# A change to a kernel

A Trainium2 kernel in raw Bass. Each change is traced through the code before it is run; then its result is given, and at the end why.

## The inputs

From the reference program:

~~~python
kernel_name = 'mk_sandwich_d1_jaxref_r4_6e304d'
~~~

The reference program's inputs, by name, type and shape:

~~~text
L0_attn_x: float32 [8, 1024, 256]
L0_attn_norm_w: float32 [256]
L0_attn_in_proj_w: float32 [256, 1024]
L0_attn_conv_w: float32 [512, 1, 4]
L0_attn_conv_b: float32 [512]
L0_attn_A_log: float32 [512, 16]
L0_attn_D: float32 [512]
L0_attn_x_proj_w: float32 [512, 33]
L0_attn_dt_proj_w: float32 [1, 512]
L0_attn_dt_proj_b: float32 [512]
L0_attn_out_proj_w: float32 [512, 256]
L0_ffn_gate_weight: float32 [16, 256]
L0_ffn_e_bias: float32 [16]
L0_ffn_gate_proj: float32 [16, 128, 256]
L0_ffn_up_proj: float32 [16, 128, 256]
L0_ffn_down_proj: float32 [16, 256, 128]
~~~

## The kernel

This version passes the check below. Parts that the changes do not touch are left out, as marked.

~~~python
from contextlib import ExitStack
import numpy as np
import concourse.bass as bass
from concourse import mybir
F32 = mybir.dt.float32
I32 = mybir.dt.int32
ALU = mybir.AluOpType
ACT = mybir.ActivationFunctionType
AX = mybir.AxisListType
P = 128
BATCH, SEQ, DM = 8, 1024, 256
DI, NS, TAPS = 512, 16, 4
NE, NG, DE, TOPK, TOPG = 16, 4, 128, 4, 2
CH = 256
TB = CH // P
KM = DM // P
MT = DI // P
NCH = SEQ // CH
NTILE = BATCH * MT
SG = 4
CB = P // SG
NSIG = NS // SG
NBETA = P // CB
UNITS = NSIG * NBETA
NA, NH, NTH = 2, 6, 3
SLOT = [0, 1, 2, 3, 4, 5, 0, 1, 2, 3, 0, 1, 4, 5, 2, 3]
POOL_BETAS = (1, 3)
PAIRS = NE // 2
STEPS = TB * PAIRS
TH = [n % NTH for n in range(STEPS - 1)] + [1]
HIST = TAPS - 1
# ... lines 32 to 43 stand in the diff
    for a, b in zip(cuts, cuts[1:]):
        out.append((a, b, {p: f <= a < f + NTILE for p, f in PARTS.items()}))
    return out
def rsqrt_names(tag):
    return [f"{tag}_half", f"{tag}_guess"] + [f"{tag}_{s}{n}" for n in range(3) for s in ("a", "b", "y")]
TICK = {}
def settle(eng):
    if eng is TICK.get("engine"):
        eng.sem_inc(TICK["sem"], 1)
class Steps:
    def __init__(self, sem, names):
        self.sem, self.names, self.per, self.at = sem, names, len(names), 0
        assert len(set(names)) == len(names)
    def credit(self, eng):
        eng.sem_inc(self.sem, self.per)
    def done(self, ins, name):
        assert self.names[self.at % self.per] == name, (name, self.names[self.at % self.per])
        self.at += 1
        ins.then_inc(self.sem, 1)
    def wait(self, eng, it, name):
        eng.wait_ge(self.sem, it * self.per + (self.per + self.names.index(name) + 1))
        settle(eng)
# ... lines 66 to 70 left out
class Moves:
    def __init__(self, sem, n=1):
        self.sem, self.per = sem, 16 * n
    def credit(self, eng):
        eng.sem_inc(self.sem, self.per)
    def add(self, ins):
        ins.then_inc(self.sem, 16)
    def wait(self, eng, it):
        eng.wait_ge(self.sem, it * self.per + 2 * self.per)
        settle(eng)
def sandwich_kernel(nc, x, w_in, w_out, w_gu, w_dn, w_x, w_rt, cols, alog, ebias, consts, sel_dt, keep, out):
    with ExitStack() as ctx:
        def sb(name, shape, dt=F32):
            return ctx.enter_context(nc.sbuf_tensor(name, shape, dt))
        def pb(name):
            return ctx.enter_context(nc.psum_tensor(name, [P, 512], F32))
        def sem(name):
            return ctx.enter_context(nc.semaphore(name))
        def scratch(name, shape):
            return nc.dram_tensor(name, shape, F32, kind="Internal").ap()
        dt_d = scratch("dt_d", (BATCH * DI, SEQ))
        dx_d = scratch("dx_d", (BATCH * DI, SEQ))
        xc_d = scratch("xc_d", (BATCH * DI, SEQ))
# ... lines 94 to 100 stand in the diff
        def chunk(t, b, j):
            return t.rearrange("(b m p) (j t) -> b j p m t", m=MT, p=P, j=NCH)[b, j]
        def tile_of(t, i):
            return t.rearrange("(i p) t -> i p t", p=P)[i]
# ... lines 105 to 121 left out
        before = Cst[:, P + CB:P + CB + NE * NE]
        before_g = Cst[:, P + CB + NE * NE:P + CB + NE * NE + NG * NG]
        xin = sb("xin", [P, TB, DM])
        fx = sb("fx", [P, 2 * TB * DM])
        xT = fx[:, TB * DM:].rearrange("p (q t) -> p q t", q=KM)
        low = fx[:, :].rearrange("p (m t) -> p m t", m=MT)
# ... lines 128 to 135 stand in the diff
        f_st = sb("f_st", [P, TB, 6])
        f_mv = sb("f_mv", [P, TB, 2])
        f_w = sb("f_w", [P, 3, 2 * TB])
        mark = sb("mark", [P, 1])
# ... lines 140 to 148 left out
        rn = sb("rn", [P, TB, DM])
        x1 = fx[:, 0:TB * DM].rearrange("p (b h) -> p b h", b=TB)
# ... lines 151 to 154 left out
        R = rn[:, :, :].rearrange("p b h -> p (b h)")[:, 0:12 * TB * NE].rearrange("p (k e) -> p k e", k=12)
        assert MT * CH == 2 * TB * NE * NE
        RR = y2[:, :, :].rearrange("p (k m) t -> p k (m t)", k=2)
        comb = sb("comb", [P, TB * NE])
# ... lines 159 to 163 left out
        x1m = sb("x1m", [P, TB, DM])
        z_st = sb("z_st", [P, TB, 6])
        z_mv = sb("z_mv", [P, TB, 2])
        z_w = sb("z_w", [P, 3, TB])
# ... lines 168 to 175 stand in the diff
        f_act = Steps(sem("f_act"), ["xT", "e0", "e1", "e2", "e3", "silu_z", "silu_x", "xd"]
                      + [f"{k}{m}" for m in range(MT) for k in ("abs", "relu")] + ["exp", "ln"])
        s_act = Steps(sem("s_act"), ["ad"] + [f"dA{n}" for n in range(UNITS)])
        s_u = Steps(sem("s_u"), [f"u{n}" for n in range(UNITS) if n % NBETA not in POOL_BETAS])
        s_up = Steps(sem("s_up"), [f"u{n}" for n in range(UNITS) if n % NBETA in POOL_BETAS])
        s_sc = Steps(sem("s_sc"), [f"h{n}" for n in range(UNITS)])
        s_hc = Steps(sem("s_hc"), [f"c{n}" for n in range(UNITS)])
        s_pe = Steps(sem("s_pe"), [f"y{s}" for s in range(NSIG)])
        y_dve = Steps(sem("y_dve"), ["skip0", "skip1"])
# ... lines 185 to 191 stand in the diff
        m_in = Steps(sem("m_in"), ["x2m", "cm"])
        m_pe_g = Steps(sem("m_pe_g"), [f"g{n}" for n in range(STEPS)])
        m_pe_t = Steps(sem("m_pe_t"), [f"t{n}" for n in range(STEPS)])
        m_pe_d = Steps(sem("m_pe_d"), [f"d{n}" for n in range(STEPS)])
        m_th = Steps(sem("m_th"), [f"th{n}" for n in range(STEPS)])
        m_aT = Steps(sem("m_aT"), [f"aT{n}" for n in range(STEPS)])
        m_my = Steps(sem("m_my"), [f"my{b}" for b in range(TB)])
        m_dve = Steps(sem("m_dve"), [s for n in range(STEPS) for s in (f"a{n}", f"e{n}", f"f{n}")])
# ... lines 200 to 210 stand in the diff
        block = ctx.enter_context(nc.Block())
        early = [(ADall, alog), (Cst, consts), (Cols, cols), (Win, w_in), (Wx, w_x), (SelDt, sel_dt)]
        late = [(Wout, w_out), (Wrt, w_rt), (Ebias, ebias), (Wgu, w_gu), (Wdn, w_dn)]
# ... lines 214 to 221 stand in the diff
                    sp.dma_start(t[tuple(slice(None) for _ in src.shape)], src).then_inc(done, 16)
            load_weights(early, ld_w)
            def load_tile(i, betas=range(NBETA)):
                for beta in betas:
                    rows = slice(beta * CB, (beta + 1) * CB)
                    s_act.wait(sp, i - 1, f"dA{UNITS - NBETA + beta}")
                    ld_dt[beta].add(sp.dma_start(dtr[:, beta, :], tile_of(dt_d, i)[rows, :].partition_broadcast(SG)))
                    of_u(beta).wait(sp, i - 1, f"u{UNITS - NBETA + beta}")
                    ld_dt[beta].add(sp.dma_start(dxr[:, beta, :], tile_of(dx_d, i)[rows, :].partition_broadcast(SG)))
            def load_bc(b, sigmas=range(NSIG)):
                last = b * NCH - 1
                for s in sigmas:
                    end = (s + 1) * NBETA - 1
                    for k, t in enumerate((Bb, Cb)):
                        if k == 0:
                            for steps in (s_u, s_up):
                                steps.wait(sp, last, [u for u in steps.names if int(u[1:]) <= end][-1])
                        else:
                            s_hc.wait(sp, last, f"c{end}")
                        src = bc_d.rearrange("(b k s g) t -> b k s g t", b=BATCH, k=2, g=SG)[b, k, s]
# ... lines 242 to 263 stand in the diff
                if on["P"]:
                    if on["Y"]:
                        st_y.wait(sp, i - FIRST_Y)
                    p_dve.wait(sp, cp - 1, "comb")
                    ld_y2.add(sp.dma_start(y2[:, :, :], chunk(y_d, b - 1, j)))
# ... lines 269 to 311 stand in the diff
                    if j1 > j0:
                        whole(b, j0, j1, on)
                    body(b, j1, on, -1 < b < BATCH - 1, True)
                elif j1 - j0 == 1:
# ... lines 316 to 319 left out
            parts_at = lambda i: next(on for a, e, on in segments() if a <= i < e)
            segs = segments()
            def row(b):
                j = 0
                while j < NCH:
                    i = b * NCH + j
                    seg = next(((a, e, on) for a, e, on in segs if a <= i < e), None)
                    if seg is None:
                        return
                    a, e, on = seg
# ... lines 330 to 355 stand in the diff
                if a == FIRST_P:
                    eng.wait_ge(ld_w2, 16 * len(late))
# ... lines 358 to 365 stand in the diff
                s.credit(pe)
            pe.wait_ge(ld_w, 16 * len(early))
            pe.wait_ge(w_dve, 1)
            def body(k, on, base=0):
                i = k + base
                cf, cp, cm_, cz = i - FIRST_F, i - FIRST_P, i - FIRST_M, i - FIRST_Z
                def gate_up(n):
                    if n == 0:
                        m_in.wait(pe, cm_, "x2m")
                    g = GU[n % 2]
                    m_dve.wait(pe, cm_ if n >= 2 else cm_ - 1, f"f{(n - 2) % STEPS}")
# ... lines 377 to 381 left out
                def turn(c, n):
                    m_dve.wait(pe, c, f"f{n}")
                    m_aT.wait(pe, c if n >= 1 else c - 1, f"aT{(n - 1) % STEPS}")
# ... lines 385 to 397 left out
                def add_states(tile, s):
                    if s == 0:
                        y_dve.wait(pe, tile - 1, "skip1")
                    s_hc.wait(pe, tile, f"c{(s + 1) * NBETA - 1}")
                    for h in range(2):
                        for beta in range(NBETA):
                            mm = pe.matmul(Y[h][beta * CB:(beta + 1) * CB, :], sel_y,
                                           hs[:, SLOT[s * NBETA + beta], h * 512:(h + 1) * 512],
# ... lines 406 to 412 stand in the diff
                            mm = pe.transpose(FB[:, q * CH + b * P:q * CH + (b + 1) * P],
                                              xin[:, b, q * P:(q + 1) * P], ident)
                    f_pe.done(mm, "tr")
                def f_in(r):
                    f_act.wait(pe, cf, "xT" if r == 0 else f"e{r - 1}")
                    for m in range(2):
                        for q in range(KM):
                            c0 = (2 * r + m) * P
                            mm = pe.matmul(FB[:, m * CH:(m + 1) * CH], Win[:, q, c0:c0 + P], xT[:, q, :],
                                           start=(q == 0), stop=(q == KM - 1))
                    f_pe.done(mm, f"ip{r}")
                def f_x():
                    f_act.wait(pe, cf, "silu_x")
# ... lines 426 to 429 left out
                def f_dt():
                    f_act.wait(pe, cf, "xd")
                    f_pe.done(pe.matmul(FB[:, CH:2 * CH], SelDt[:, :], xd[:, :], start=True, stop=True), "db")
                def p_out(b):
                    if b == 0:
                        ld_y2.wait(pe, cp)
                        p_act.wait(pe, cp - 1, "sig")
                    for m in range(MT):
                        mm = pe.matmul(PBK[:, b * DM:(b + 1) * DM], y2[:, m, b * P:(b + 1) * P], Wout[:, m, :],
                                       start=(m == 0), stop=(m == MT - 1))
                    p_pe.done(mm, f"op{b}")
                def p_turn():
                    p_dve.wait(pe, cp, "x21")
# ... lines 443 to 447 left out
                def p_route():
                    p_act.wait(pe, cp, "x2T")
                    for b in range(TB):
                        for q in range(KM):
# ... lines 452 to 464 stand in the diff
                    for lag, step in ((2, turn), (3, down)):
                        if on["M"] and n >= lag:
                            step(cm_, n - lag)
                        if on["Z"] and n < lag:
                            step(cz, n - lag + STEPS)
                    if on["Y"] and n == 0:
# ... lines 471 to 477 stand in the diff
        def _(act):
            for s in (f_act, s_act, p_act, m_in, m_th, m_aT, m_my):
                s.credit(act)
            act.wait_ge(ld_w, 16 * len(early))
            act.activation(ADall[:, :, 0:UNITS], ADall[:, :, 0:UNITS], ACT.Exp).then_inc(w_act, 1)
            act.wait_ge(w_dve, 2)
            def body(k, on, base=0):
                i = k + base
                cf, cp, cm_, cz = i - FIRST_F, i - FIRST_P, i - FIRST_M, i - FIRST_Z
                def decay(n):
# ... lines 488 to 492 left out
                    if n < NBETA:
                        ld_dt[beta].wait(act, i)
                    s_sc.wait(act, i if n >= NA else i - 1, f"h{(n - NA) % UNITS}")
                    s_act.done(act.activation(dA[:, n % NA, :], dtr[:, beta, :], ACT.Exp, scale=Acur[:, n:n + 1]),
                               f"dA{n}")
                def tanh(n):
                    m_pe_g.wait(act, cm_, f"g{n}")
                    back, m = user_before(TH, n)
                    m_pe_t.wait(act, cm_ + back, f"t{m}")
                    m_th.done(act.activation(th[:, TH[n], :], GU[n % 2][:, 0:2 * DE], ACT.Tanh, scale=0.5), f"th{n}")
                def evac(c, n):
                    m_pe_t.wait(act, c, f"t{n}")
                    m_pe_d.wait(act, c if n >= 2 else c - 1, f"d{(n - 2) % STEPS}")
                    m_aT.done(act.activation(aT[:, n % 2, :], TR[:, 0:2 * DE], ACT.Copy), f"aT{n}")
                def evac_y(c, b):
                    m_pe_d.wait(act, c, f"d{(b + 1) * PAIRS - 1}")
                    z_dve.wait(act, c - 1, "o1")
                    m_my.done(act.activation(my[:, b, :], MY[:, b * DM:(b + 1) * DM], ACT.Copy), f"my{b}")
# ... lines 511 to 516 stand in the diff
                    src = FB[:, :].rearrange("p (m t) -> p m t", m=2)
                    if r < 2:
                        if r == 0:
                            f_dve.wait(act, cf - 1, "dx")
                            st_dt.wait(act, cf - 1)
# ... lines 522 to 528 stand in the diff
                    f_act.wait(act, cf, "e3")
                    f_act.done(act.activation(sz[:, :, :], sz[:, :, :], ACT.Silu), "silu_z")
                    f_dve.wait(act, cf, f"c3{MT - 1}")
                    f_act.done(act.activation(xc[:, :, :], xc[:, :, :], ACT.Silu), "silu_x")
                def f_xd():
                    f_pe.wait(act, cf, "xp")
                    st_xd.wait(act, cf - 1)
                    f_act.done(act.activation(xd[:, :], FB[0:2 * NS + 1, 0:CH], ACT.Copy), "xd")
                def f_sp():
                    f_pe.wait(act, cf, "db")
                    st_sz.wait(act, cf)
                    f_dve.wait(act, cf, "hist")
# ... lines 541 to 544 left out
                    f_act.wait(act, cf, f"abs{MT - 1}")
                    f_act.done(act.activation(sz[:, :, :], sz[:, :, :], ACT.Exp, scale=-1.0), "exp")
                def f_ln():
                    f_dve.wait(act, cf, "lost")
                    f_act.done(act.activation(sz[:, :, :], sz[:, :, :], ACT.Ln, bias=1.0), "ln")
                def p_x2T():
                    p_pe.wait(act, cp, "tr")
                    m_in.wait(act, cp - 1, "x2m")
                    p_act.done(act.activation(x2T[:, :, :], PBK[:, :].rearrange("p (q t) -> p q t", q=KM), ACT.Copy), "x2T")
                def p_sig():
                    p_pe.wait(act, cp, "rt")
                    p_dve.wait(act, cp - 1, "comb")
                    p_act.done(act.activation(R[:, 0, :], PBK[:, 0:TB * NE], ACT.Sigmoid), "sig")
                def take_x():
                    m_pe_g.wait(act, cm_ - 1, f"g{STEPS - 1}")
                    p_act.wait(act, cm_, "x2T")
                    m_in.done(act.activation(x2m[:, :, :], x2T[:, :, :], ACT.Copy), "x2m")
                def take_c():
                    m_dve.wait(act, cm_ - 1, f"f{STEPS - 1}")
                    p_dve.wait(act, cm_, "comb")
                    m_in.done(act.activation(cm[:, :], comb[:, :], ACT.Copy), "cm")
                for n in range(STEPS):
# ... lines 567 to 575 left out
                    if on["M"]:
# ... lines 577 to 579 left out
                        if n == PAIRS + 2:
                            evac_y(cm_, 0)
                    if on["Z"]:
                        if n < 2:
                            evac(cz, n - 2 + STEPS)
# ... lines 585 to 606 stand in the diff
        def _(pool):
            for s in (s_up, s_hc, y_pool, f_pool):
                s.credit(pool)
            def body(k, on, base=0):
                i = k + base
                cf = i - FIRST_F
                def inputs(n):
                    s, beta = divmod(n, NBETA)
                    if s == 0:
                        ld_dt[beta].wait(pool, i)
                    ld_bc[s].wait(pool, i // NCH)
                    back, m = user_before(SLOT, n)
                    s_pe.wait(pool, i + back, f"y{m // NBETA}")
                    s_up.done(pool.tensor_tensor(hs[:, SLOT[n], :], dxr[:, beta, :], Bb[:, s, :], ALU.mult), f"u{n}")
                for n in range(UNITS):
                    if on["S"]:
# ... lines 623 to 629 stand in the diff
                        y_dve.wait(pool, i - FIRST_Y, "skip1")
                        y_pool.done(pool.tensor_tensor(yt[:, :], yt[:, :], gt[:, :], ALU.mult), "gate")
                    if on["S"]:
                        s_sc.wait(pool, i, f"h{n}")
                        if n % NBETA == 0:
                            ld_bc[n // NBETA].wait(pool, i // NCH)
                        h = hs[:, SLOT[n], :]
                        s_hc.done(pool.tensor_tensor(h, h, Cb[:, n // NBETA, :], ALU.mult), f"c{n}")
# ... lines 638 to 644 stand in the diff
                ins = dve.tensor_scalar(Win[:, q, :], Win[:, q, :], norm_w[:, q:q + 1], None, ALU.mult)
            ins.then_inc(w_dve, 1)
            dve.wait_ge(w_act, 1)
            dve.tensor_scalar(ADall[:, :, 0:UNITS], ADall[:, :, 0:UNITS], -1.0, None, ALU.mult).then_inc(w_dve, 1)
            dve.memset(xb[:, :, :], 0.0).then_inc(w_dve, 1)
# ... lines 650 to 656 stand in the diff
                    steps.done(emit(), name)
                def rsqrt(steps, it, tag, w, after):
                    v, y, a = w[:, 0, :], w[:, 1, :], w[:, 2, :]
                    op(steps, it, f"{tag}_half", lambda: dve.tensor_scalar(
                        a.bitcast(I32), v.bitcast(I32), 1, None, ALU.logical_shift_right), after)
                    yield
                    op(steps, it, f"{tag}_guess", lambda: dve.tensor_scalar(
                        y.bitcast(I32), a.bitcast(I32), -1.0, RSQRT_MAGIC, ALU.mult, ALU.add), f"{tag}_half")
                    yield
                    last = f"{tag}_guess"
                    for n in range(3):
                        op(steps, it, f"{tag}_a{n}", lambda: dve.scalar_tensor_tensor(
                            out=a, in0=y, scalar=-0.5, in1=y, op0=ALU.mult, op1=ALU.mult), last)
                        yield
                        op(steps, it, f"{tag}_b{n}", lambda: dve.tensor_tensor(a, a, v, ALU.mult), f"{tag}_a{n}")
                        yield
                        op(steps, it, f"{tag}_y{n}", lambda: dve.scalar_tensor_tensor(
                            out=y, in0=a, scalar=1.5, in1=y, op0=ALU.add, op1=ALU.mult), f"{tag}_b{n}")
                        last = f"{tag}_y{n}"
                        yield
                def stats(steps, it, pre, src, st, mv, after):
                    for b in range(TB):
                        op(steps, it, f"{pre}bn{b}", lambda: dve.bn_stats(st[:, b, :], src[:, b, :]), *after)
                        yield
                    op(steps, it, f"{pre}both", lambda: dve.memset(mark[:, :], 0.0), f"{pre}bn1")
# ... lines 682 to 703 stand in the diff
                def part_f2():
                    st_dx.wait(dve, cf - 1)
                    f_act.wait(dve, cf, "e1")
                    for t in range(TAPS):
                        for m in range(MT):
                            src = xb[:, m, t:t + CH]
                            if t == 0:
                                op(f_dve, cf, f"c{t}{m}", lambda: dve.tensor_scalar(
                                    xc[:, m, :], src, conv_w[:, m, t:t + 1], conv_b[:, m:m + 1], ALU.mult, ALU.add))
                            else:
                                op(f_dve, cf, f"c{t}{m}", lambda: dve.scalar_tensor_tensor(
# ... lines 715 to 720 stand in the diff
                def part_f3():
                    f_act.wait(dve, cf, "exp")
                    if on["P"]:
                        st_x1.wait(dve, cp)
                        p_dve.wait(dve, cp, "x21")
                    op(f_dve, cf, "near", lambda: dve.tensor_scalar(low, sz[:, :, :], 1.0, -1.0, ALU.add, ALU.add))
# ... lines 727 to 732 stand in the diff
                    st_xc.wait(dve, cf)
                    f_pe.wait(dve, cf, "xp")
                    op(f_dve, cf, "dx", lambda: dve.tensor_tensor(xc[:, :, :], dt, xc[:, :, :], ALU.mult), "dt")
                    yield
                def inputs(n):
                    s, beta = divmod(n, NBETA)
                    if s == 0:
                        ld_dt[beta].wait(dve, i)
                    if beta == 0:
                        ld_bc[s].wait(dve, i // NCH)
                    back, m = user_before(SLOT, n)
                    s_pe.wait(dve, i + back, f"y{m // NBETA}")
                    s_u.done(dve.tensor_tensor(hs[:, SLOT[n], :], dxr[:, beta, :], Bb[:, s, :], ALU.mult), f"u{n}")
                def scan(n):
                    s_act.wait(dve, i, f"dA{n}")
                    of_u(n % NBETA).wait(dve, i, f"u{n}")
                    s_sc.done(dve.tensor_tensor_scan(hs[:, SLOT[n], :], dA[:, n % NA, :], hs[:, SLOT[n], :], 0.0,
                                                     ALU.mult, ALU.add), f"h{n}")
                def part_y():
                    s_pe.wait(dve, iy, f"y{NSIG - 1}")
                    ld_yt.wait(dve, iy)
                    for h in range(2):
                        op(y_dve, iy, f"skip{h}", lambda: dve.scalar_tensor_tensor(
                            out=yt[:, h * 512:(h + 1) * 512], in0=yt[:, h * 512:(h + 1) * 512],
# ... lines 757 to 766 stand in the diff
                    yield
                    yield from rsqrt(p_dve, cp, "r", p_w, "w1")
                    for b in range(TB):
                        op(p_dve, cp, f"o{b}", lambda: dve.tensor_scalar(
                            rn[:, b, :], rn[:, b, :], p_mv[:, b, 0:1], p_w[:, 1, b:b + 1], ALU.subtract, ALU.mult), "r_y2")
                        yield
                    op(p_dve, cp, "x1", lambda: dve.tensor_tensor(x1, rn[:, :, :], x1, ALU.add), "o1")
# ... lines 774 to 782 left out
                def part_p2():
                    p_act.wait(dve, cp, "sig")
# ... lines 785 to 831 left out
                    m_in.wait(dve, cp - 1, "cm")
                    op(p_dve, cp, "comb", lambda: dve.scalar_tensor_tensor(
                        out=comb[:, :].rearrange("p (b e) -> p b e", b=TB), in0=wv, scalar=0.5,
                        in1=wr.unsqueeze(2).broadcast_to([P, TB, NE]), op0=ALU.mult, op1=ALU.mult), "wr")
                    yield
                def expert(n):
                    b, p = divmod(n, PAIRS)
                    g = GU[n % 2]
                    m_th.wait(dve, cm_, f"th{n}")
# ... lines 841 to 844 left out
                    if n == 0:
                        m_in.wait(dve, cm_, "cm")
# ... lines 847 to 853 left out
                def part_z():
                    m_my.wait(dve, cz, f"my{TB - 1}")
                    ld_x1.wait(dve, cz)
                    yield from stats(z_dve, cz, "", my, z_st, z_mv, ())
                    op(z_dve, cz, "w1", lambda: dve.tensor_scalar(z_w[:, 0, :], z_mv[:, :, 1], LN_EPS, None, ALU.add), "ag1")
                    yield
                    yield from rsqrt(z_dve, cz, "r", z_w, "w1")
                    for b in range(TB):
                        op(z_dve, cz, f"o{b}", lambda: dve.tensor_scalar(
                            my[:, b, :], my[:, b, :], z_mv[:, b, 0:1], z_w[:, 1, b:b + 1], ALU.subtract, ALU.mult), "r_y2")
# ... lines 864 to 870 stand in the diff
                        for c in list(left):
                            if next(chains[c], "end") == "end":
                                del left[c]
# ... lines 874 to 898 left out
def kernel(**inputs):
# ... lines 900 to 911 left out
    before = (i_[None, :] < i_[:, None]).astype(np.float32).reshape(1, -1)
# ... lines 913 to 915 left out
    keep = np.ones((NCH, P, 1), np.float32)
    keep[NCH - 1] = 0.0
    arrays = dict(
# ... lines 919 to 932 left out
        keep=keep,
# ... lines 934 to 936 left out
    for name, a in arrays.items():
        a = np.ascontiguousarray(a)
        feed[f"in_{name}"] = a
        args.append(nc.dram_tensor(f"in_{name}", a.shape, mybir.dt.from_np(a.dtype), kind="ExternalInput").ap())
# ... lines 941 to 944 left out
~~~

## The check

Each version is built for the chip and then run in the instruction-level simulator with its race detector on. The run must end, and the outputs must be finite and agree with the reference within bounds. A version can fail by a data race, a semaphore race, a deadlock, NaN or inf, wrong values, a read of memory that it has not written, or a refusal by the build. The simulator fills memory that was never written with NaN and refuses most reads of bytes that still belong to an earlier tile.

## Change 1, to the kernel above

~~~diff
--- before.py
+++ after.py
@@ -32,12 +32,12 @@
 assert len(SLOT) == UNITS == STEPS == len(TH)
 LN_EPS, RMS_EPS = 1e-5, 1e-6
 RSQRT_MAGIC = float(0x5F3759DF)
-FIRST_F, FIRST_S, FIRST_Y, FIRST_P, FIRST_M, FIRST_Z = -NCH, 0, 1, NCH, NCH + 1, NCH + 2
-PARTS = dict(F=FIRST_F, S=FIRST_S, Y=FIRST_Y, P=FIRST_P, M=FIRST_M, Z=FIRST_Z)
+FIRST_E, FIRST_F, FIRST_S, FIRST_Y, FIRST_P, FIRST_M, FIRST_Z = -NCH - 2, -NCH - 1, 0, 1, NCH, NCH + 1, NCH + 2
+PARTS = dict(E=FIRST_E, F=FIRST_F, S=FIRST_S, Y=FIRST_Y, P=FIRST_P, M=FIRST_M, Z=FIRST_Z)
 ALL = 99
-PLAN = {0: dict(F1=9), 1: dict(Y=2, F1=ALL), 3: dict(Z=7), 4: dict(Z=7), 5: dict(Z=ALL, F2=4),
-        6: dict(F2=7), 7: dict(P1=7, F2=ALL), 8: dict(P1=10), 9: dict(P1=10), 10: dict(P1=ALL),
-        11: dict(F3=2), 13: dict(P2=9), 14: dict(P2=9, F3=ALL), 15: dict(P2=ALL)}
+PLAN = {1: dict(Y=2, E1=3), 2: dict(E1=9), 3: dict(E1=5, F2=4), 4: dict(E1=ALL, F2=4, Z=5),
+        5: dict(F2=5, Z=6), 6: dict(F2=ALL, P1=8, Z=ALL), 7: dict(P1=11), 8: dict(P1=11), 9: dict(P1=ALL),
+        11: dict(F3=2), 12: dict(P2=6), 13: dict(P2=5, F4=1), 14: dict(P2=6, F4=1), 15: dict(P2=ALL)}
 def segments():
     cuts = sorted({f for f in PARTS.values()} | {f + NTILE for f in PARTS.values()})
     out = []
@@ -94,7 +94,6 @@
         sz_d = scratch("sz_d", (BATCH * DI, SEQ))
         y_d = scratch("y_d", (BATCH * DI, SEQ))
         bc_d = scratch("bc_d", (BATCH * 2 * NS, SEQ))
-        xn_d = scratch("xn_d", (BATCH * SEQ, DM))
         x1_d = scratch("x1_d", (BATCH * SEQ, DM))
         def tokens(t, c):
             return t.rearrange("(c b p) h -> c p b h", b=TB, p=P)[c]
@@ -128,8 +127,7 @@
         xb = sb("xb", [P, MT, HIST + CH])
         xc = sb("xc", [P, MT, CH])
         sz = sb("sz", [P, MT, CH])
-        xn = sz[:, 0:2, :]
-        assert DM == CH and TB == 2
+        ln1 = sb("ln1", [P, NTILE, 2 * TB])
         dt = xb[:, :, HIST:HIST + CH]
         xd = sb("xd", [2 * NS + 1, CH])
         kp = sb("kp", [P, 1])
@@ -168,8 +166,9 @@
         Y = [pb("Y0"), pb("Y1")]
         GU = [pb("GU0"), pb("GU1")]
         TR, MY, FB, PBK = pb("TR"), pb("MY"), pb("FB"), pb("PBK")
-        f_dve = Steps(sem("f_dve"), ["bn0", "bn1", "both", "ag0", "ag1", "w1", "w2"] + rsqrt_names("r")
-                      + ["xn0", "xn1", "xr0", "xr1"] + [f"c{k}{m}" for k in range(TAPS) for m in range(MT)]
+        e_dve = Steps(sem("e_dve"), ["bn0", "bn1", "both", "ag0", "ag1", "w1", "w2"] + rsqrt_names("r")
+                      + ["mean", "dev", "xr0", "xr1"])
+        f_dve = Steps(sem("f_dve"), [f"c{k}{m}" for k in range(TAPS) for m in range(MT)]
                       + ["hist", "near", "lost", "dt", "dx"])
         f_pool = Steps(sem("f_pool"), ["ln"])
         f_pe = Steps(sem("f_pe"), ["tr", "ip0", "ip1", "ip2", "ip3", "xp", "db"])
@@ -185,7 +184,7 @@
         y_pool = Steps(sem("y_pool"), ["gate"])
         route = (["sfc", "hi", "lo", "t1", "t2a", "t2b", "t2", "gs", "ggt", "geq", "gq", "ga", "gr", "gm",
                   "tmp", "gt", "eq", "eqb", "ad", "rk", "w", "ws", "we", "wr", "comb"])
-        p_dve = Steps(sem("p_dve"), ["r", "bn0", "bn1", "both", "ag0", "ag1", "w1"] + rsqrt_names("r") + ["o0", "o1", "x1"]
+        p_dve = Steps(sem("p_dve"), ["xn0", "xn1", "r", "bn0", "bn1", "both", "ag0", "ag1", "w1"] + rsqrt_names("r") + ["o0", "o1", "x1"]
                       + ["Bbn0", "Bbn1", "Bboth", "Bag0", "Bag1", "Bw1"] + rsqrt_names("q") + ["x20", "x21"] + route)
         p_pe = Steps(sem("p_pe"), ["op0", "op1", "tr", "rt"])
         p_act = Steps(sem("p_act"), ["x2T", "sig"])
@@ -200,11 +199,11 @@
         z_dve = Steps(sem("z_dve"), ["bn0", "bn1", "both", "ag0", "ag1", "w1"] + rsqrt_names("r") + ["o0", "o1", "out"])
         ld_w, ld_w2 = sem("ld_w"), sem("ld_w2")
         w_act, w_dve = sem("w_act"), sem("w_dve")
-        ld_xin = Moves(sem("ld_xin"), 2)
+        ld_xin, ld_kp = Moves(sem("ld_xin")), Moves(sem("ld_kp"))
         ld_dt = [Moves(sem(f"ld_dt{b}"), 2) for b in range(NBETA)]
         ld_bc = [Moves(sem(f"ld_bc{s}"), 2) for s in range(NSIG)]
-        ld_yt, ld_y2, ld_p, ld_x1 = Moves(sem("ld_yt"), 2), Moves(sem("ld_y2")), Moves(sem("ld_p"), 2), Moves(sem("ld_x1"))
-        st_xn, st_sz, st_xc, st_xd, st_dt, st_dx = (Moves(sem(f"st_{k}")) for k in ("xn", "sz", "xc", "xd", "dt", "dx"))
+        ld_yt, ld_y2, ld_p, ld_x1 = Moves(sem("ld_yt"), 2), Moves(sem("ld_y2")), Moves(sem("ld_p")), Moves(sem("ld_x1"))
+        st_sz, st_xc, st_xd, st_dt, st_dx = (Moves(sem(f"st_{k}")) for k in ("sz", "xc", "xd", "dt", "dx"))
         st_y, st_x1, st_out = (Moves(sem(f"st_{k}")) for k in ("y", "x1", "out"))
         def of_u(beta):
             return s_up if beta in POOL_BETAS else s_u
@@ -214,8 +213,8 @@
         @block.sync
         def _(sp):
             TICK.update(engine=sp, sem=sem("sp_tick"))
-            for m in (ld_xin, *ld_dt, *ld_bc, ld_yt, ld_y2, ld_p, ld_x1,
-                      st_xn, st_sz, st_xc, st_xd, st_dt, st_dx, st_y, st_x1, st_out):
+            for m in (ld_xin, ld_kp, *ld_dt, *ld_bc, ld_yt, ld_y2, ld_p, ld_x1,
+                      st_sz, st_xc, st_xd, st_dt, st_dx, st_y, st_x1, st_out):
                 m.credit(sp)
             def load_weights(lot, done):
                 for t, src in lot:
@@ -242,22 +241,22 @@
                         ld_bc[s].add(sp.dma_start(t[:, s, :], src.unsqueeze(1).broadcast_to([SG, CB, SEQ])))
             def body(b, j, on, fetch, ends_row):
                 i = b * NCH + j
-                cf, cp, cz = i - FIRST_F, i - FIRST_P, i - FIRST_Z
-                if on["F"]:
-                    f_pe.wait(sp, cf - 1, "tr")
-                    ld_xin.add(sp.dma_start(xin[:, :, :], tokens(x, cf)))
-                    f_dve.wait(sp, cf - 1, "hist")
-                    ld_xin.add(sp.dma_start(kp[:, :], keep[j]))
+                ce, cf, cp, cz = i - FIRST_E, i - FIRST_F, i - FIRST_P, i - FIRST_Z
+                fb, fj = (b + 2, 0) if ends_row else (b + 1, j + 1)
                 if on["P"]:
-                    p_dve.wait(sp, cp - 1, "comb")
                     st_x1.wait(sp, cp - 1)
                     f_dve.wait(sp, cf - 1 if on["F"] else NTILE - 1, "dt")
-                    ld_p.add(sp.dma_start(rn[:, :, :], tokens(xn_d, cp)))
                     ld_p.add(sp.dma_start(x1, tokens(x, cp)))
                 if on["Z"]:
                     st_out.wait(sp, cz - 1)
                     st_x1.wait(sp, cz)
                     ld_x1.add(sp.dma_start(x1m[:, :, :], tokens(x1_d, cz)))
+                if on["F"]:
+                    f_dve.wait(sp, cf - 1, "hist")
+                    ld_kp.add(sp.dma_start(kp[:, :], keep[fj]))
+                if on["E"]:
+                    f_pe.wait(sp, ce - 1, "tr")
+                    ld_xin.add(sp.dma_start(xin[:, :, :], tokens(x, ce)))
                 if on["Y"]:
                     y_pool.wait(sp, i - FIRST_Y, "gate")
                     st_y.add(sp.dma_start(tile_of(y_d, i - FIRST_Y), yt[:, :]))
@@ -269,43 +268,42 @@
                 if on["S"]:
                     st_y.wait(sp, i - FIRST_Y)
                     y_pool.wait(sp, i - FIRST_Y, "gate")
+                    for st in (st_xc, st_sz):
+                        st.wait(sp, b * NCH + NCH - 1)
                     ld_yt.add(sp.dma_start(yt[:, :], tile_of(xc_d, i)))
                     ld_yt.add(sp.dma_start(gt[:, :], tile_of(sz_d, i)))
-                if on["F"]:
-                    f_dve.wait(sp, cf, "xn1")
-                    st_xn.add(sp.dma_start(tokens(xn_d, cf), xn[:, :, :]))
                 if on["Z"]:
                     z_dve.wait(sp, cz, "out")
                     st_out.add(sp.dma_start(tokens(out, cz), x1m[:, :, :]))
-                if on["F"]:
-                    f_act.wait(sp, cf, "silu_z")
-                    st_sz.add(sp.dma_start(chunk(sz_d, b + 1, j), sz[:, :, :]))
-                    f_act.wait(sp, cf, "silu_x")
-                    st_xc.add(sp.dma_start(chunk(xc_d, b + 1, j), xc[:, :, :]))
                 if on["P"]:
                     p_dve.wait(sp, cp, "x1")
                     st_x1.add(sp.dma_start(tokens(x1_d, cp), x1))
                 if on["F"]:
+                    f_act.wait(sp, cf, "silu_z")
+                    st_sz.add(sp.dma_start(chunk(sz_d, fb, fj), sz[:, :, :]))
+                    f_act.wait(sp, cf, "silu_x")
+                    st_xc.add(sp.dma_start(chunk(xc_d, fb, fj), xc[:, :, :]))
                     f_act.wait(sp, cf, "xd")
                     st_xd.add(sp.dma_start(
-                        bc_d.rearrange("(b r) (j t) -> b j r t", b=BATCH, j=NCH)[b + 1, j], xd[0:2 * NS, :]))
-                    if fetch and ends_row:
-                        st_xd.wait(sp, cf)
-                        load_bc(b + 1, range(NSIG - 1))
-                if fetch and not ends_row:
-                    load_tile(i + 1, range(NBETA - 1))
+                        bc_d.rearrange("(b r) (j t) -> b j r t", b=BATCH, j=NCH)[fb, fj], xd[0:2 * NS, :]))
+                if fetch and ends_row:
+                    for st in (st_xd, st_dt, st_dx):
+                        st.wait(sp, b * NCH + 2 * NCH - 1)
+                    load_bc(b + 1, range(NSIG - 1))
+                if fetch:
+                    load_tile(i + 1, range(NBETA // 2))
                 if on["F"]:
                     f_dve.wait(sp, cf, "dt")
-                    st_dt.add(sp.dma_start(chunk(dt_d, b + 1, j), dt))
+                    st_dt.add(sp.dma_start(chunk(dt_d, fb, fj), dt))
+                if fetch:
+                    load_tile(i + 1, range(NBETA // 2, NBETA - 1))
+                if on["F"]:
                     f_dve.wait(sp, cf, "dx")
-                    st_dx.add(sp.dma_start(chunk(dx_d, b + 1, j), xc[:, :, :]))
-                if fetch and ends_row:
-                    for st in (st_sz, st_xc, st_dt, st_dx):
-                        st.wait(sp, cf)
-                    load_tile(i + 1)
-                    load_bc(b + 1, range(NSIG - 1, NSIG))
-                elif fetch:
+                    st_dx.add(sp.dma_start(chunk(dx_d, fb, fj), xc[:, :, :]))
+                if fetch:
                     load_tile(i + 1, range(NBETA - 1, NBETA))
+                    if ends_row:
+                        load_bc(b + 1, range(NSIG - 1, NSIG))
             def whole(b, j0, j1, on):
                 if j1 == NCH:
                     j1 -= 1
@@ -330,26 +328,26 @@
                     j1 = min(NCH, e - b * NCH)
                     whole(b, j, j1, on)
                     j = j1
-            lead_in = parts_at(-NCH)
-            body(-1, 0, lead_in, False, False)
+            body(-2, NCH - 2, parts_at(FIRST_E), False, False)
+            body(-2, NCH - 1, parts_at(FIRST_F), False, True)
             load_weights(late, ld_w2)
-            with sp.Fori(1, NCH) as j:
-                body(-1, j, lead_in, False, False)
-            for st in (st_sz, st_xc, st_xd, st_dt, st_dx):
+            row(-1)
+            for st in (st_xd, st_dt, st_dx):
                 st.wait(sp, NCH - 1)
             load_bc(0)
             load_tile(0)
             row(0)
             row(1)
             all_parts = parts_at(2 * NCH)
-            with sp.Fori(2, BATCH - 1) as b:
+            with sp.Fori(2, BATCH - 2) as b:
                 with sp.Fori(0, NCH - 1) as j:
                     body(b, j, all_parts, True, False)
                 body(b, NCH - 1, all_parts, True, True)
+            row(BATCH - 2)
             row(BATCH - 1)
             row(BATCH)
             row(BATCH + 1)
-            for st, n in ((st_xn, NTILE), (st_y, NTILE), (st_x1, NTILE), (st_out, NTILE)):
+            for st, n in ((st_y, NTILE), (st_x1, NTILE), (st_out, NTILE)):
                 st.wait(sp, n - 1)
         def run(eng, body):
             for a, e, on in segments():
@@ -358,8 +356,8 @@
                 if e - a == 1:
                     body(a, on)
                 else:
-                    with eng.Fori(a - FIRST_F, e - FIRST_F) as k:
-                        body(k, on, FIRST_F)
+                    with eng.Fori(a - FIRST_E, e - FIRST_E) as k:
+                        body(k, on, FIRST_E)
         @block.tensor
         def _(pe):
             for s in (f_pe, s_pe, p_pe, m_pe_g, m_pe_t, m_pe_d):
@@ -406,7 +404,7 @@
                                            start=(s == 0), stop=(s == NSIG - 1), tile_position=(0, beta * CB))
                     s_pe.done(mm, f"y{s}")
                 def f_turn():
-                    f_dve.wait(pe, cf, "xr1")
+                    e_dve.wait(pe, cf, "xr1")
                     f_act.wait(pe, cf - 1, f"relu{MT - 1}")
                     for q in range(KM):
                         for b in range(TB):
@@ -452,13 +450,17 @@
                             mm = pe.matmul(PBK[:, b * NE:(b + 1) * NE], x2T[:, q, b * P:(b + 1) * P], Wrt[:, q, :],
                                            start=(q == 0), stop=(q == KM - 1))
                     p_pe.done(mm, "rt")
-                at = {}
+                at = {n: [] for n in range(STEPS)}
                 if on["F"]:
-                    at.update({2: [f_turn], 3: [lambda: f_in(0)], 4: [lambda: f_in(1)], 5: [lambda: f_in(2)],
-                               6: [lambda: f_in(3)], 9: [f_x], 10: [f_dt]})
+                    for n, r in ((1, 0), (2, 1), (3, 2), (6, 3)):
+                        at[n].append(lambda r=r: f_in(r))
+                    at[9].append(f_x)
+                    at[10].append(f_dt)
                 if on["P"]:
-                    for n, f in ((5, lambda: p_out(0)), (6, lambda: p_out(1)), (11, p_turn), (12, p_route)):
-                        at[n] = at.get(n, []) + [f]
+                    for n, f in ((4, lambda: p_out(0)), (5, lambda: p_out(1)), (10, p_turn), (11, p_route)):
+                        at[n].append(f)
+                if on["F"]:
+                    f_turn()
                 for n in range(STEPS):
                     if on["M"]:
                         gate_up(n)
@@ -471,7 +473,7 @@
                         add_states(i - FIRST_Y, NSIG - 1)
                     if on["S"] and n and n % NBETA == 0:
                         add_states(i, n // NBETA - 1)
-                    for f in at.get(n, []):
+                    for f in at[n]:
                         f()
             run(pe, body)
         @block.scalar
@@ -511,6 +513,7 @@
                 def f_xT():
                     f_pe.wait(act, cf, "tr")
                     f_pe.wait(act, cf - 1, "ip3")
+                    f_dve.wait(act, cf - 1, "dt")
                     f_act.done(act.activation(xT, FB[:, :].rearrange("p (q t) -> p q t", q=KM), ACT.Copy), "xT")
                 def f_ev(r):
                     f_pe.wait(act, cf, f"ip{r}")
@@ -522,7 +525,7 @@
                         dst = xb[:, 2 * r:2 * r + 2, HIST:HIST + CH]
                     else:
                         if r == 2:
-                            st_xn.wait(act, cf)
+                            f_pool.wait(act, cf - 1, "ln")
                         dst = sz[:, 2 * r - 4:2 * r - 2, :]
                     f_act.done(act.activation(dst, src, ACT.Copy), f"e{r}")
                 def f_silu():
@@ -585,22 +588,23 @@
                         if n == 2:
                             evac_y(cz, 1)
                     if on["F"]:
-                        if n == 2:
+                        if n == 0:
                             f_xT()
-                        if 3 <= n < 7:
-                            f_ev(n - 3)
+                        for m, r in ((1, 0), (2, 1), (3, 2), (6, 3)):
+                            if n == m:
+                                f_ev(r)
                         if n == 8:
                             f_silu()
                         if n == 9:
                             f_xd()
                         if n == 10:
                             f_sp()
-                        if n == 12:
+                        if n == 11:
                             f_ln()
                     if on["P"]:
+                        if n == 10:
+                            p_x2T()
                         if n == 11:
-                            p_x2T()
-                        if n == 12:
                             p_sig()
             run(act, body)
         @block.gpsimd
@@ -623,7 +627,7 @@
                         for m in range(0 if n == 0 else n + 2, min(n + 3, UNITS)):
                             if m % NBETA in POOL_BETAS:
                                 inputs(m)
-                    if on["F"] and n == 13:
+                    if on["F"] and n == 12:
                         f_act.wait(pool, cf, "ln")
                         f_pool.done(pool.tensor_tensor(low, low, sz[:, :, :], ALU.add), "ln")
                     if on["Y"] and n == 2:
@@ -638,7 +642,7 @@
             run(pool, body)
         @block.vector
         def _(dve):
-            for s in (f_dve, s_u, s_sc, y_dve, p_dve, m_dve, z_dve):
+            for s in (e_dve, f_dve, s_u, s_sc, y_dve, p_dve, m_dve, z_dve):
                 s.credit(dve)
             dve.wait_ge(ld_w, 16 * len(early))
             for q in range(KM):
@@ -650,7 +654,7 @@
             dve.wait_ge(w_dve, 3)
             def body(k, on, base=0):
                 i = k + base
-                cf, cp, cm_, cz, iy = i - FIRST_F, i - FIRST_P, i - FIRST_M, i - FIRST_Z, i - FIRST_Y
+                ce, cf, cp, cm_, cz, iy = i - FIRST_E, i - FIRST_F, i - FIRST_P, i - FIRST_M, i - FIRST_Z, i - FIRST_Y
                 def op(steps, it, name, emit, *after):
                     for a in after[-1:]:
                         steps.wait(dve, it, a)
@@ -682,22 +686,21 @@
                     for b in range(TB):
                         op(steps, it, f"{pre}ag{b}", lambda: dve.bn_aggr(mv[:, b, :], st[:, b, :]))
                         yield
-                def part_f():
-                    ld_xin.wait(dve, cf)
-                    yield from stats(f_dve, cf, "", xin, f_st, f_mv, ())
-                    op(f_dve, cf, "w1", lambda: dve.tensor_scalar(f_w[:, 0, 0:TB], f_mv[:, :, 1], LN_EPS, None, ALU.add), "ag1")
-                    yield
-                    op(f_dve, cf, "w2", lambda: dve.tensor_scalar(
+                def part_e():
+                    ld_xin.wait(dve, ce)
+                    yield from stats(e_dve, ce, "", xin, f_st, f_mv, ())
+                    op(e_dve, ce, "w1", lambda: dve.tensor_scalar(f_w[:, 0, 0:TB], f_mv[:, :, 1], LN_EPS, None, ALU.add), "ag1")
+                    yield
+                    op(e_dve, ce, "w2", lambda: dve.tensor_scalar(
                         f_w[:, 0, TB:2 * TB], f_mv[:, :, 1], 1.0 + RMS_EPS, LN_EPS * RMS_EPS, ALU.mult, ALU.add))
                     yield
-                    yield from rsqrt(f_dve, cf, "r", f_w, "w2")
-                    f_pool.wait(dve, cf - 1, "ln")
+                    yield from rsqrt(e_dve, ce, "r", f_w, "w2")
+                    for k, (name, src) in enumerate((("mean", f_mv[:, :, 0]), ("dev", f_w[:, 1, 0:TB]))):
+                        op(e_dve, ce, name, lambda: dve.tensor_scalar(
+                            ln1[:, ce, k * TB:(k + 1) * TB], src, 1.0, None, ALU.mult), "r_y2")
+                        yield
                     for b in range(TB):
-                        op(f_dve, cf, f"xn{b}", lambda: dve.tensor_scalar(
-                            xn[:, b, :], xin[:, b, :], f_mv[:, b, 0:1], f_w[:, 1, b:b + 1], ALU.subtract, ALU.mult), "r_y2")
-                        yield
-                    for b in range(TB):
-                        op(f_dve, cf, f"xr{b}", lambda: dve.tensor_scalar(
+                        op(e_dve, ce, f"xr{b}", lambda: dve.tensor_scalar(
                             xin[:, b, :], xin[:, b, :], f_mv[:, b, 0:1], f_w[:, 1, TB + b:TB + b + 1],
                             ALU.subtract, ALU.mult))
                         yield
@@ -715,6 +718,7 @@
                                     out=xc[:, m, :], in0=src, scalar=conv_w[:, m, t:t + 1], in1=xc[:, m, :],
                                     op0=ALU.mult, op1=ALU.add), f"c{t - 1}{m}")
                             yield
+                    ld_kp.wait(dve, cf)
                     op(f_dve, cf, "hist", lambda: dve.tensor_scalar(
                         xb[:, :, 0:HIST], xb[:, :, CH:CH + HIST], kp[:, 0:1], None, ALU.mult))
                     yield
@@ -727,6 +731,7 @@
                     yield
                     op(f_dve, cf, "lost", lambda: dve.tensor_tensor(low, sz[:, :, :], low, ALU.subtract), "near")
                     yield
+                def part_f4():
                     f_pool.wait(dve, cf, "ln")
                     op(f_dve, cf, "dt", lambda: dve.tensor_tensor(dt, dt, low, ALU.add))
                     yield
@@ -757,10 +762,15 @@
                             scalar=ADall[:, iy % MT, UNITS:UNITS + 1], in1=Y[h][:, :], op0=ALU.mult, op1=ALU.add))
                         yield
                 def part_p():
+                    ld_p.wait(dve, cp)
+                    for b in range(TB):
+                        op(p_dve, cp, f"xn{b}", lambda: dve.tensor_scalar(
+                            rn[:, b, :], x1[:, b, :], ln1[:, cp, b:b + 1], ln1[:, cp, TB + b:TB + b + 1],
+                            ALU.subtract, ALU.mult))
+                        yield
                     p_pe.wait(dve, cp, f"op{TB - 1}")
-                    ld_p.wait(dve, cp)
                     op(p_dve, cp, "r", lambda: dve.tensor_tensor(
-                        rn[:, :, :], PBK[:, :].rearrange("p (b h) -> p b h", b=TB), rn[:, :, :], ALU.add))
+                        rn[:, :, :], PBK[:, :].rearrange("p (b h) -> p b h", b=TB), rn[:, :, :], ALU.add), "xn1")
                     yield
                     yield from stats(p_dve, cp, "", rn, p_st, p_mv, ("r",))
                     op(p_dve, cp, "w1", lambda: dve.tensor_scalar(p_w[:, 0, :], p_mv[:, :, 1], LN_EPS, None, ALU.add), "ag1")
@@ -864,7 +874,7 @@
                         yield
                     op(z_dve, cz, "out", lambda: dve.tensor_tensor(x1m[:, :, :], my[:, :, :], x1m[:, :, :], ALU.add), "o1")
                     yield
-                chains = dict(F1=part_f(), F2=part_f2(), F3=part_f3(), P1=part_p(), P2=part_p2(), Z=part_z(), Y=part_y())
+                chains = dict(E1=part_e(), F2=part_f2(), F3=part_f3(), F4=part_f4(), P1=part_p(), P2=part_p2(), Z=part_z(), Y=part_y())
                 def shuffle(n):
                     left = {c: k for c, k in PLAN.get(n, {}).items() if on[c[0]]}
                     while left:
~~~

### Trace

1. Hunks in order.
 - Stage table: new E (first i = -6). F starts at -5. PLAN is rebuilt with E1 and F4.
 - `xn_d` dropped. `xn` (alias of `sz`) dropped. `ln1` [P, 32, 4] added, 512 B per partition.
 - `e_dve` split from `f_dve`. `p_dve` gains `xn0`, `xn1`. `ld_kp` added, `ld_p` and `ld_xin` have one move each, `st_xn` gone.
 - sync body: blocks moved, `fb, fj` indices, `p_dve.wait(sp, cp - 1, "comb")` removed before the P load, waits on `st_xc`/`st_sz` moved to the yt load, `load_tile` split in three.
 - sync prologue and row split changed. `run` is based on FIRST_E.
 - PE: `f_turn` first in the body, f_in at 1, 2, 3, 6. FB and PBK are touched.
 - ACT: xT at 0, extra wait on `dt`; `e2` waits pool `ln`. Pool `ln` at 12.
 - DVE: `part_e` saves mean and deviation; `part_p` rebuilds xn from x1 and ln1; F4 split off.

2. Stage arithmetic. NCH=4, NTILE=32, so E runs i=-6..25, F -5..26, S 0..31, Y 1..32, P 4..35, M 5..36, Z 6..37. With i=4b+j, cf=i+5=4(b+1)+(j+1). At j=3 that is row b+2, chunk 0, which is what `fb, fj` give. First trip: `body(-2, 3)` gives cf=0, fb=0, fj=0. Middle: i=7 gives cf=12, row 3 chunk 0. Last: i=26, b=6, j=2 gives cf=31, row 7 chunk 3. The `keep[fj]` index follows the same tile, so the history reset lands on chunk 3.

3. Does any engine miss a segment? Cuts are -6, -5, 0, 1, 4, 5, 6, 26, 27, 32, 33, 36, 37, 38. The sync loop takes rows 2..5 (i up to 23) with all parts on. Row 6 is unrolled by segments and splits at 26 and 27. This agrees with the other engines.

4. `e_dve` list against its emission: bn0, bn1, both, ag0, ag1, w1, w2, eleven rsqrt names, mean, dev, xr0, xr1, i.e. 22 steps. PLAN gives 3+9+5=17, then ALL at n=4. F2 has 17 steps: 4+4+5, then ALL. P1 starts with xn0, xn1, r, matching `p_dve`. F4 emits dt at 13 and dx at 14. `done` asserts hold.

5. Is `ln1` ready for P? Tile t is written at i=t-6 and read at i=t+4. `mean` waits for `r_y2`. For DVE to read its own write, completion must be known: PE waits `e_dve ... "xr1"`, ACT waits `f_pe "tr"`, and DVE waits `f_act "e1"` in the next trip. Last tile: E(31) at i=25, F(31) at 26 makes that chain, read at 35. Closed. As a per-partition scalar `ln1[:, cp, b:b+1]` is fp32 in SBUF with a register index, like `ADall[:, iy % MT, ...]`.

6. `xin`: load of tile ce waits `f_pe.wait(sp, ce - 1, "tr")`, and ce-1=cf. PE issues that transpose first in the same trip, after `e_dve xr1` of cf from the previous trip. At i=-6 the wait is for index -1, met by the credit. No cycle: DVE's E1 waits for the load, the load for PE, PE for older DVE and ACT work.

7. `fx`: xT is the upper 512 floats, x1 the lower 512, low is all 1024. `f_xT` now runs at n=0, and `f_dve.wait(act, cf - 1, "dt")` holds it behind the last reader of low. FB is protected by the PE wait on relu3 of cf-1. `e2` writes sz after pool `ln` of cf-1, and st_sz of cf-1 was waited in `f_sp`. `kp` load waits `hist` of cf-1, and `hist` waits `ld_kp`.

8. Row loads: at i=4b+3 sync waits tile 4b+7 of st_xd, st_dt, st_dx. That is cf-1, already issued. For the yt load, st_xc and st_sz of 4b+3 are also old. For b=7 the index is 31, stored at i=26. Closed. `load_tile` for beta 0 and 1 waits dA12, dA13 of i, which do not depend on the dt store, so no deadlock appears.

9. Removed wait, `rn`: no DMA writes rn any more. xn0 writes it on DVE after the previous route chain, which DVE knows complete: `take_c` on ACT waits `p_dve` "comb" of that tile before `m_in` "cm", and DVE waits for "cm" in `expert(0)`, before P1 starts at n=6; and `sig` on ACT was consumed by `p_act.wait(dve, cp, "sig")`. Fine for rn.

10. Did that wait also guard x1? The load is `ld_p.add(sp.dma_start(x1, tokens(x, cp)))`. Now it waits only for `st_x1` of cp-1 and `dt` of `cf - 1 if on["F"] else NTILE - 1`. After `"x1"` writes x1, the second norm (Bbn0 .. x21) follows. Its lines are left out, but `part_f3` waits `p_dve.wait(dve, cp, "x21")` before overwriting low, which marks x21 as the last user of x1. Store of x1 is issued on `p_dve "x1"`, sixteen or more DVE steps before x21, so `st_x1` says nothing about those reads.

11. With F on, dt(cf-1) comes after near(cf-1), after x21(cp-1): safe through i=27 (dt(31) was at 26). From i=28, `dt` is the constant tile 31 and orders nothing new. Another order exists while sync fetches: `load_tile(i+1)` waits dA12.. of i, which needs scan h10, and PLAN ends P1 at n=9. The exact scan position in the DVE loop is not printed; taking it in the natural place, that covers the loads while fetch is on.

12. i=31: b=7, ends_row, fetch is `-1 < b < BATCH - 1`, false. F is off. After `p_dve.wait(sp, 27, "x1")` and the x1 store, sync has nothing left in the trip. At i=32 the first block waits st_x1(27) and dt(31), then loads x tile 28 into x1. DVE's Bbn0..x21 of tile 27 read the same bytes with no edge to the load. The comb wait for tile 27 survives only at the y2 load, later on the same queue. i=33 repeats: before load 29 sync has seen comb(27), gate(31), Z out and x1(28), never x21(28). i=34 and 35 likewise.

13. Could timing hide it? PLAN puts x1 in the n=8 batch and x21 at the end of n=9, with expert work between, against a store plus a load of about 2 µs each. An ordering detector needs no actual overlap. The Trainium skill's DMA page states that the ordering a kernel author has is the completion semaphore, and none links these.

14. Weighing: schedule, indices, ln1, xin and FB close. The open fault is the unordered DMA write into x1 against DVE reads of the previous tile's second norm, once F has ended and fetch has stopped. Wrong values could follow from it but need real overlap. The forecast is a data race in the tail. The residual doubt is the unprinted second-norm lines.

Verdict before the run: it fails with a data race (chance of passing: 13 in 100).

### Result

The version failed with a data race.

~~~text
RaceCondition: Single-core race (core 0)
WRITE(fx) without proper synchronization with prior op READ(fx) which is DVE instruction #5826, but this WRITE is only synchronized with DVE instructions through #5825. The current op is SDMA packets on HWDGE queue of SP (qSPDynamicHW) engines 0,1,2,3,4,5,6,7,8,9,10,11,12,13,14,15 (#786 on engine 0).
Prior Instruction I-10206 : DVE BNStats wait:S[p_dve]>=R[DVE_tmp_10203] out=[dt.float32@p_st_set:[[12, 128], [1, 6]]] in=[dt.float32@fx_set:[[1024, 128], [1, 256]]]  update:S[p_dve]++1
Current Instruction I-2093 :  SP DMACopy out=[dt.float32@fx_set:[[1024, 128], [256, 2], [1, 256]]] in=[dt.float32@in_x_set+1835008:[[256, 128], [32768, 2], [1, 256]]] queue=qSPDynamicHW mode=Copy oob_is_err=True cce_op=AluOpType.bypass single_packet=False ant_dge_precooked=True  update:S[ld_p]+=16
~~~

## Trying a fix

Step 12 found this: source offset 1835008 over 65536 elements per tile is 28, so I-2093 loads x tile 28 at i=32; the prior `BNStats` reading `fx` is most likely `Bbn0` of tile 27. The load must again wait for the second norm's last reader, `x21`.

~~~diff
--- before.py
+++ after.py
@@ -247,4 +247,5 @@
                     st_x1.wait(sp, cp - 1)
                     f_dve.wait(sp, cf - 1 if on["F"] else NTILE - 1, "dt")
+                    p_dve.wait(sp, cp - 1, "x21")
                     ld_p.add(sp.dma_start(x1, tokens(x, cp)))
                 if on["Z"]:
~~~

With `p_dve.wait(sp, cp - 1, "x21")` each x load follows the previous tile's second norm, also at i=32 to 35. The index -1 is met by the credit. `x21` belongs to the trip before, whose loads are already issued, so no cycle appears. The run had reached i=32, which leaves only tail trips untested. Remaining risks are a later reader of `x1` in the left-out lines, another tail race, or wrong values. Chance of passing: 88 in 100.

The patched version passed the check.

The passing run confirms that `p_dve.wait(sp, cp - 1, "x21")` supplies the missing order and that the tail trips hold no further fault that this check finds; the patched version was not run on a chip. It cures the fault. Given up, where no other wait already gave this order, is any start of that load, and of the loads queued behind it on SP, before `x21` of the previous tile. A wait on `comb` there would also do, with more order. That `x21` is the last reader rests on left-out lines, supported by the wait in `part_f3`.

## Why change 1 failed

The deciding rule: what orders a DMA after another engine's work is a semaphore wait that its issuer passes before it issues the DMA; the Trainium skill's DMA page says that any such wait happens on the issuing sequencer before dispatch.

Before the change, `p_dve.wait(sp, cp - 1, "comb")` stood ahead of both loads in the P block. It was there for `rn`, but it also held the x load until the previous tile's route had ended, and so until its second norm had ended.

A chip could be harmed: nothing holds the load once the store lands, roughly 2 µs after it is issued, while the rest of the P1 chain still precedes `"x21"`. The failing version was not run on a chip.

The trace in hindsight. Steps 10 to 12 decided it, and they hold: the store's wait covers too little, the `dt` wait turns constant after F ends, and i=31 has no fetch. That the named read belongs to tile 27 follows from the waits: `st_x1` of tile 27 orders the load after that tile's `"x1"`, and the second norm of tile 28 comes after the load. Recounted: E has 22 steps, with PLAN turns of 3+9+5 before ALL. P1 has 42 steps, and PLAN gives it 8+11+11=30 turns before n=9, where `both` and `Bboth` take no turn of their own, so `"x1"`, the 23rd step, falls at n=8 and `"x21"` at n=9. Steps 10 and 11 rested on left-out lines for the second norm and for the scan's position. The named read and the pass of the patched version support the first. That i=32 is the first load reported fits the second. No second fault showed. Step 1 is wrong in one word: what `part_e` saves as `dev` is the reciprocal of the deviation, by which `part_p` multiplies.

To carry over. When a wait is dropped, check everything that the same engine issues later and that leaned on it, in the tail trips too, where a substitute wait may turn constant or its stage may be off.
